# A change to a kernel

A Trainium2 kernel in raw Bass. Each change is traced through the code before it is run; then its result is given, and at the end why.

## The inputs

From the reference program:

~~~python
kernel_name = 'mk_perceiver_d1_seqx_r4_7771d5'
~~~

The reference program's inputs, by name, type and shape:

~~~text
x: float32 [64, 64, 256]
ctx_768: float32 [64, 256, 192]
L0_xattn_Wq: float32 [256, 1024]
L0_xattn_Wk: float32 [192, 1024]
L0_xattn_Wv: float32 [192, 1024]
L0_xattn_Wo: float32 [1024, 256]
L0_xattn_bo: float32 [256]
L0_attn_wq: float32 [1024, 256]
L0_attn_wk: float32 [1024, 256]
L0_attn_wv: float32 [1024, 256]
L0_attn_wo: float32 [256, 1024]
L0_ffn_router_kernel_DE: float32 [256, 8]
L0_ffn_kernel_gating_EDF: float32 [8, 256, 512]
L0_ffn_kernel_up_EDF: float32 [8, 256, 512]
L0_ffn_kernel_down_EFD: float32 [8, 512, 256]
~~~

## The kernel

This version passes the check below. Parts that the changes do not touch are left out, as marked.

~~~python
from contextlib import ExitStack
import concourse.bass as bass
from concourse import mybir
ALU = mybir.AluOpType
ACT = mybir.ActivationFunctionType
AX_X = mybir.AxisListType.X
F32 = mybir.dt.float32
F32R = mybir.dt.float32r
P = 128
HEAD = 64
FILLS = 9
EPS = 1e-5
MASKED = -1e30
DMA = 16
def wait(eng, sem, value):
    if isinstance(value, int) and value <= 0:
        return
    eng.wait_ge(sem, value)
def f32(ap):
    return ap.bitcast(F32)
def split_hi_act(nc, hi, src, scale=None):
    if scale is None:
        return nc.scalar.copy(hi, src)
    return nc.scalar.mul(hi, src, scale)
def round_pool(nc, hi, src, zero):
    return nc.gpsimd.tensor_tensor(hi, src, zero[:].to_broadcast(list(src.shape)), ALU.add)
def split_lo_dve(nc, lo, src, hi, scale=None):
    if scale is None:
        return nc.vector.tensor_tensor(lo, src, f32(hi), ALU.subtract)
    return nc.vector.scalar_tensor_tensor(out=lo, in0=src, scalar=scale, in1=f32(hi),
                                          op0=ALU.mult, op1=ALU.subtract)
# ... lines 32 to 37 left out
def layer_kernel(nc, x, ctx_t, wq, wk, wv, wo, bo, sq, sk, sv, so, router, w_gate, w_up, w_down, out):
    NTOK, D = x.shape
    TILES = NTOK // P
    DC = D // P
    _, C, TJ = ctx_t.shape
    J = TJ // 2
    REM = C - P
    E = wq.shape[1]
    PAIRS = E // P
    GROUPS = TILES // 2
    STEPS = TILES * PAIRS
    EXPERTS, _, F = w_gate.shape
    FC = F // P
    HALF = 512
    SCALE = HEAD ** -0.5
    assert REM == HEAD and DC == 2 and PAIRS == 8 and HALF == 2 * J and E == 2 * HALF
    with ExitStack() as root:
        def sem(name):
            return root.enter_context(nc.semaphore(name))
        def sbuf(stack, name, shape, dt=F32):
            return stack.enter_context(nc.sbuf_tensor(name, shape, dt))
        def psum(stack, name, shape=(P, HALF)):
            return stack.enter_context(nc.psum_tensor(name, list(shape), F32))
        x_sb = sbuf(root, "x_sb", [P, TILES, D])
        ident = sbuf(root, "ident", [P, P])
# ... lines 63 to 96 stand in the diff
            return dict(
                stats=sbuf(stack, f"ln_stats_{phase}", [P, 2, 6]),
                mv=sbuf(stack, f"ln_mv_{phase}", [P, 2, 2]),
                veps=sbuf(stack, f"ln_veps_{phase}", [P, 2]),
                rstd=sbuf(stack, f"ln_rstd_{phase}", [P, 2]),
                xn=sbuf(stack, f"ln_xn_{phase}", [P, 2, D]),
                gate=sbuf(stack, f"ln_gate_{phase}", [P, 1]), s_gate=sem(f"ln_gate_done_{phase}"),
                s_stats=sem(f"ln_stats_done_{phase}"), s_mv=sem(f"ln_mv_done_{phase}"),
                s_veps=sem(f"ln_veps_done_{phase}"), s_rstd=sem(f"ln_rstd_done_{phase}"),
                s_xn=sem(f"ln_xn_done_{phase}"))
        def ln_stats(dve, ln, g):
            wait(dve, ln["s_xn"], 2 * g)
            for u in range(2):
                nc.vector.bn_stats(ln["stats"][:, u, :], x_sb[:, 2 * g + u, :]).then_inc(ln["s_stats"], 1)
# ... lines 111 to 120 left out
        def ln_apply(dve, ln, g):
            dve.wait_ge(ln["s_rstd"], g + 1)
            for u in range(2):
                nc.vector.tensor_scalar(ln["xn"][:, u, :], x_sb[:, 2 * g + u, :], ln["mv"][:, u, 0:1],
                                        ln["rstd"][:, u:u + 1], ALU.subtract, ALU.mult).then_inc(ln["s_xn"], 1)
        SLOT_TILES = 2 * TILES + 2 * EXPERTS + 1
        assert SLOT_TILES % FILLS == 0
# ... lines 128 to 144 stand in the diff
                nc.gpsimd.memset(ident[:], 0.0).then_inc(s_const, 1)
                nc.gpsimd.memset(mask[:], 0.0).then_inc(s_const, 1)
                nc.gpsimd.memset(neg_half[:], -0.5).then_inc(s_const, 1)
                nc.gpsimd.memset(zero[:], 0.0).then_inc(s_const, 1)
                pool.wait_ge(s_const, 5)
                nc.gpsimd.affine_select(out=ident[:], in_=ident[:], compare_op=ALU.not_equal, fill=1.0, base=0,
                                        pattern=[[-1, P]], channel_multiplier=1).then_inc(s_const, 1)
                nc.gpsimd.affine_select(out=mask[:], in_=mask[:], compare_op=ALU.is_ge, fill=MASKED, base=0,
                                        pattern=[[0, 4], [-1, P]], channel_multiplier=1).then_inc(s_const, 1)
                pool.wait_ge(s_const, 7)
                nc.gpsimd.memset(mask[HEAD:P, :, 0:HEAD], MASKED).then_inc(s_const, 1)
                pool.wait_ge(s_const, 8)
        with ExitStack() as ph:
            bo_b = sbuf(ph, "bo_b", [P, D])
            wq_hi, wq_lo = pair_of(ph, "wq", DC * E)
# ... lines 160 to 173 stand in the diff
            cx_rem = sbuf(ph, "cx_rem", [P, 2, HALF], F32R)
            qbd_hi = sbuf(ph, "qbd_hi", [P, PAIRS, 4, P], F32R)
# ... lines 176 to 178 left out
            v_sb = sbuf(ph, "v_sb", [P, 4, E])
            p_sb = sbuf(ph, "p_sb", [P, 4, HALF])
            pt_sb = sbuf(ph, "pt_sb", [P, 2, HALF])
            ot_hi = sbuf(ph, "ot_hi", [P, PAIRS, P], F32R)
            ot_lo = sbuf(ph, "ot_lo", [P, PAIRS, P], F32R)
            xt_hi = sbuf(ph, "xt_hi", [P, DC, 2 * P], F32R)
            xt_lo = sbuf(ph, "xt_lo", [P, DC, 2 * P], F32R)
            nmax = sbuf(ph, "nmax", [P, 4, 2])
# ... lines 187 to 192 stand in the diff
            t_ps = psum(ph, "t_ps")
            o_ps = psum(ph, "o_ps")
            m_ps = psum(ph, "m_ps")
            y_ps = psum(ph, "y_ps")
            s_bo = sem("x_bo_loaded")
# ... lines 198 to 202 left out
            q_mm, q_hi_done, q_done = sem("x_q_mm"), sem("x_q_hi"), sem("x_q_split")
# ... lines 204 to 210 left out
            def run_tiles(eng, tile):
                for u in range(2):
                    tile(u, u, first=(u == 0), last=False, look=True)
                with eng.Fori(1, GROUPS - 1) as g:
                    for u in range(2):
                        tile(2 * g + u, u, first=False, last=False, look=True)
                for u in range(2):
                    tile(TILES - 2 + u, u, first=False, last=(u == 1), look=False)
                tile(TILES, 0, first=False, last=False, look=False, drain=True)
# ... lines 220 to 234 stand in the diff
            @block.gpsimd
            def _(pool):
                nc.gpsimd.memset(f32(qbd_hi[:]), 0.0).then_inc(s_zero, 1)
                nc.gpsimd.memset(f32(qbd_lo[:]), 0.0).then_inc(s_zero, 1)
                def split_part(t, u, part):
                    raw = ctx_raw[:, u]
                    if part == 0:
                        pool.wait_ge(s_raw[u], 3 * DMA * (t // 2 + 1))
# ... lines 243 to 250 left out
                def tile(t, u, first, last, look, drain=False):
                    for p in range(PAIRS):
# ... lines 253 to 262 left out
                        if p == 6 and not first:
                            pool.wait_ge(y_added, t)
                            if isinstance(t, int) and t == 1:
                                pool.wait_ge(s_bo, DMA)
# ... lines 267 to 273 left out
            def _(pe):
                def project_q(m, pair):
                    wait(pe, q_done, m)
                    c = slice(pair * P, (pair + 1) * P)
                    three_pass(pe, m_ps[:, 0:2 * P], [
                        x for d in range(DC) for x in hi_lo(wq_hi[:, d * E:][:, c], wq_lo[:, d * E:][:, c],
                                                            xt_hi[:, d, :], xt_lo[:, d, :])]).then_inc(q_mm, 1)
                def turn_x(g):
                    pe.wait_ge(ln["s_xn"], 2 * g + 2)
                    wait(pe, q_done, PAIRS * g)
                    for d in range(DC):
                        for u in range(2):
                            mm = pe.transpose(m_ps[:, (2 * d + u) * P:(2 * d + u + 1) * P],
                                              ln["xn"][:, u, d * P:(d + 1) * P], ident[:])
                    mm.then_inc(xt_mm, 1)
                def tile(t, u, first, last, look, drain=False):
                    for p in range(PAIRS):
# ... lines 291 to 296 stand in the diff
                            wait(pe, k_lo_done, n)
                            c0, c1 = slice(p * P, (p + 1) * P), slice(E + p * P, E + (p + 1) * P)
                            three_pass(pe, k_ps[:], hi_lo(wk_hi[:, c0], wk_lo[:, c0], cx_hi[:, u, :], cx_lo[:, u, :]) + [
                                (wk_hi[:, c1], cx_rem[:, u, :]), (wk_lo[:, c1], cx_rem[:, u, :])]).then_inc(k_mm, 1)
                        if (not first if p < LAG_S else cur):
                            q, uq = (p - 1) % PAIRS, (u if p else 1 - u)
# ... lines 303 to 308 stand in the diff
                                mm = three_pass(pe, s_ps[1 - w][:, keys], hi_lo(
# ... lines 310 to 315 stand in the diff
                            project_q(PAIRS * (t // 2 + 1) + p - 1, p - 1)
                        if u == 0 and p == 0 and not first and cur:
                            project_q(PAIRS * (t // 2) + PAIRS - 1, PAIRS - 1)
                        if cur:
                            jt, half = p % 4, p // 4
                            wait(pe, v_done, n)
                            rows = slice(jt * P, (jt + 1) * P)
                            c0 = slice(half * HALF, (half + 1) * HALF)
                            c1 = slice(E + half * HALF, E + (half + 1) * HALF)
                            three_pass(pe, v_ps[:], hi_lo(cx_hi[:, u, rows], cx_lo[:, u, rows], wv_hi[:, c0], wv_lo[:, c0]) + [
                                (cx_rem[:, u, rows], wv_hi[:, c1]), (cx_rem[:, u, rows], wv_lo[:, c1])]).then_inc(v_mm, 1)
# ... lines 327 to 333 left out
                        if (not first if p < LAG_PV else cur):
# ... lines 335 to 339 left out
                            for b in range(2):
                                for j in range(2):
                                    k = 2 * b + j
                                    mm = pe.matmul(o_ps[:, (2 * w + b) * P:(2 * w + b + 1) * P],
                                                   v_sb[:, k, q * P:(q + 1) * P], pt_sb[:, w, k * P:(k + 1) * P],
# ... lines 345 to 362 stand in the diff
                return (ps[r, 0:2 * P].rearrange("p (b q) -> p b q", b=4), qbd[r, pair, :, h * HEAD:(h + 1) * HEAD])
            def diag(h, w):
# ... lines 365 to 370 left out
            def _(act):
                def q_hi(m, pair, used):
                    act.wait_ge(q_mm, m + 1)
                    wait(act, s_mm, used)
                    for h in range(2):
                        src, dst = heads(m_ps, qbd_hi, pair, h)
                        split_hi_act(nc, dst, src, SCALE).then_inc(q_hi_done, 1)
                def xt_hi_copy(g):
                    act.wait_ge(xt_mm, g + 1)
                    wait(act, q_mm, PAIRS * g)
                    split_hi_act(nc, xt_hi[:].rearrange("p d t -> p (d t)"), m_ps[:]).then_inc(xt_hi_done, 1)
                def tile(t, u, first, last, look, drain=False):
                    for p in range(PAIRS):
                        n = PAIRS * t + p
                        cur, w = not drain, p % 2
                        if cur:
                            act.wait_ge(k_mm, n + 1)
                            wait(act, s_mm, n - 1)
                            split_hi_act(nc, kt_hi[:, w, :], k_ps[:]).then_inc(k_hi_done, 1)
# ... lines 390 to 401 stand in the diff
                            q_hi(PAIRS * (t // 2) + PAIRS - 1, PAIRS - 1, n)
# ... lines 403 to 408 stand in the diff
                            if p >= LAG_PV:
# ... lines 410 to 421 stand in the diff
                def q_lo(m, pair):
                    dve.wait_ge(q_hi_done, 2 * m + 2)
                    for h in range(2):
                        src, dst = heads(m_ps, qbd_lo, pair, h)
                        _, hi = heads(m_ps, qbd_hi, pair, h)
                        lo = split_lo_dve(nc, dst, src, hi, SCALE)
                    lo.then_inc(q_done, 1)
                def xt_lo_copy(g):
                    dve.wait_ge(xt_hi_done, g + 1)
                    split_lo_dve(nc, xt_lo[:].rearrange("p d t -> p (d t)"), m_ps[:],
                                 xt_hi[:].rearrange("p d t -> p (d t)")).then_inc(xt_done, 1)
                def tile(t, u, first, last, look, drain=False):
                    for p in range(PAIRS):
                        n = PAIRS * t + p
                        cur, w = not drain, p % 2
                        if cur:
                            dve.wait_ge(k_hi_done, n + 1)
                            split_lo_dve(nc, kt_lo[:, w, :], k_ps[:], kt_hi[:, w, :]).then_inc(k_lo_done, 1)
                        if (not first if p < LAG_S else cur):
# ... lines 441 to 446 stand in the diff
                            q_lo(PAIRS * (t // 2) + PAIRS - 1, PAIRS - 1)
                        if (not first if p < LAG_T else cur):
                            dve.wait_ge(t_mm, n - 2)
                            wait(dve, pv_mm, n - 4)
                            nc.vector.tensor_copy(pt_sb[:, 1 - w, :], t_ps[:]).then_inc(t_done, 1)
# ... lines 452 to 454 left out
                        if w == 1 and (not first if p < LAG_PV else cur):
                            dve.wait_ge(ot_hi_done, PAIRS * t + p - 3)
                            q = (p - 4) % PAIRS
                            for h in range(2):
                                lo = split_lo_dve(nc, ot_part(ot_lo, h, q), diag(h, w), ot_part(ot_hi, h, q))
                            lo.then_inc(ot_done, 1)
                        if p == 5 and not first:
                            dve.wait_ge(y_mm, t)
                            nc.vector.tensor_tensor(x_sb[:, t - 1, :], y_ps[:, 0:D], x_sb[:, t - 1, :],
# ... lines 464 to 471 stand in the diff
                            wait(dve, xt_mm, t // 2 + 1)
                            ln_apply(dve, ln, t // 2 + 1)
# ... lines 474 to 495 stand in the diff
            qt_lo = sbuf(ph, "sqt_lo", [P, 2, 2 * P], F32R)
            kbd_hi = sbuf(ph, "skbd_hi", [P, 2, 2, 2, P], F32R)
            kbd_lo = sbuf(ph, "skbd_lo", [P, 2, 2, 2, P], F32R)
            v_sb = sbuf(ph, "sv_sb", [P, 2, E])
            sm_sb = sbuf(ph, "sm_sb", [P, 2, HALF])
            p_sb = sbuf(ph, "sp_sb", [P, 4, HALF])
            pt_sb = sbuf(ph, "spt_sb", [P, 2, HALF])
            ot_hi = sbuf(ph, "sot_hi", [P, PAIRS, 2 * P], F32R)
            ot_lo = sbuf(ph, "sot_lo", [P, PAIRS, 2 * P], F32R)
            nmax = sbuf(ph, "snmax", [P, 4, 4])
# ... lines 506 to 511 stand in the diff
            t_ps = psum(ph, "st_ps")
# ... lines 513 to 524 left out
            def run_groups(eng, group):
                for g in range(2):
                    group(g, g, first=(g == 0), look=True, look2=True)
                with eng.Fori(1, GROUPS // 2 - 1) as i:
                    for x in range(2):
                        group(2 * i + x, x, first=False, look=True, look2=True)
                for x in range(2):
# ... lines 532 to 537 stand in the diff
                nc.gpsimd.memset(f32(kbd_lo[:]), 0.0).then_inc(s_zero, 1)
                def group(g, x, first, look, look2=False, drain=False):
                    for p in range(PAIRS):
                        n = PAIRS * g + p
                        if p == 7 and look2:
                            ln_rstd(pool, ln, g + 2)
                        if (not first if p < LAG_NORM else not drain):
                            pool.wait_ge(rinv_done, n - 2)
                            prob = p_sb[:, (p - 3) % 4, :].rearrange("p (k j) -> p k j", k=4)
                            inv = rinv[:, (p - 3) % 4, :].unsqueeze(2).to_broadcast([P, 4, P])
                            nc.gpsimd.tensor_tensor(prob, prob, inv, ALU.mult).then_inc(norm_done, 1)
                for g in range(2):
                    ln_rstd(pool, ln, g)
                run_groups(pool, group)
            @block.tensor
            def _(pe):
                def turn_x(g):
                    pe.wait_ge(ln["s_xn"], 2 * g + 2)
                    wait(pe, v_done, 4 * g - 2)
                    for d in range(DC):
                        for u in range(2):
                            mm = pe.transpose(v_ps[:, (2 * d + u) * P:(2 * d + u + 1) * P],
                                              ln["xn"][:, u, d * P:(d + 1) * P], ident[:])
                    mm.then_inc(xt_mm, 1)
                def group(g, x, first, look, look2=False, drain=False):
                    for p in range(PAIRS):
                        n = PAIRS * g + p
# ... lines 565 to 570 stand in the diff
                                mm = three_pass(pe, qk_ps[w][:, i * 2 * P:(i + 1) * 2 * P], [
                                    o for d in range(DC) for o in hi_lo(
                                        hi[:, d * E + p * P:d * E + (p + 1) * P], lo[:, d * E + p * P:d * E + (p + 1) * P],
# ... lines 574 to 593 left out
                        if (not first if p < LAG_PV else cur):
# ... lines 595 to 600 left out
                            for u in range(2):
                                for h in range(2):
                                    k = 2 * u + h
                                    mm = pe.matmul(o_ps[h * HEAD:(h + 1) * HEAD, (2 * w2 + u) * P:(2 * w2 + u + 1) * P],
                                                   v_sb[:, u, q * P + h * HEAD:q * P + (h + 1) * HEAD],
                                                   pt_sb[:, w2, k * P:(k + 1) * P], start=True, stop=True)
                            mm.then_inc(pv_mm, 1)
                        if cur and w == 0:
# ... lines 609 to 614 stand in the diff
                                o for d in range(DC) for o in hi_lo(
                                    xt_hi[:, x, d, rows], xt_lo[:, x, d, rows],
                                    wv_hi[:, d * E + half * HALF:d * E + (half + 1) * HALF],
# ... lines 618 to 623 stand in the diff
                            for u in range(2):
                                tok = slice(u * P, (u + 1) * P)
# ... lines 626 to 638 left out
            def _(act):
                def xt_hi_copy(g, x):
                    act.wait_ge(xt_mm, g + 1)
                    wait(act, v_mm, 4 * (g - 1))
                    split_hi_act(nc, xt_hi[:, x].rearrange("p d t -> p (d t)"), v_ps[:]).then_inc(xt_hi_done, 1)
                def group(g, x, first, look, look2=False, drain=False):
                    for p in range(PAIRS):
                        n = PAIRS * g + p
                        cur, w = not drain, p % 2
                        if cur:
                            act.wait_ge(qk_mm, n + 1)
                            wait(act, s_mm, n - 1)
                            split_hi_act(nc, qt_hi[:, w, :], qk_ps[w][:, 0:2 * P], SCALE).then_inc(qk_hi_done, 1)
                            for h in range(2):
                                src, dst = k_part(kbd_hi, w, h)
                                split_hi_act(nc, dst, src).then_inc(qk_hi_done, 1)
                        if (not first if p < LAG_EXP else cur):
# ... lines 656 to 671 stand in the diff
                            act.wait_ge(pv_mm, n - 4)
                            if p >= LAG_PV:
                                wait(act, y_mm, g)
# ... lines 675 to 680 stand in the diff
            def _(dve):
                def xt_lo_copy(g, x):
                    dve.wait_ge(xt_hi_done, g + 1)
                    split_lo_dve(nc, xt_lo[:, x].rearrange("p d t -> p (d t)"), v_ps[:],
                                 xt_hi[:, x].rearrange("p d t -> p (d t)")).then_inc(xt_done, 1)
                def group(g, x, first, look, look2=False, drain=False):
                    for p in range(PAIRS):
                        n = PAIRS * g + p
                        cur, w = not drain, p % 2
                        if cur:
                            dve.wait_ge(qk_hi_done, 3 * n + 3)
                            split_lo_dve(nc, qt_lo[:, w, :], qk_ps[w][:, 0:2 * P], qt_hi[:, w, :], SCALE)
                            for h in range(2):
                                src, dst = k_part(kbd_lo, w, h)
                                lo = split_lo_dve(nc, dst, src, k_part(kbd_hi, w, h)[1])
                            lo.then_inc(qk_done, 1)
# ... lines 697 to 699 left out
                        if (not first if p < LAG_S else cur):
# ... lines 701 to 705 left out
                            nc.vector.tensor_reduce(nmax[:, (p - 1) % 4, :], sm_sb[:, 1 - w, :].rearrange("p (k j) -> p k j", k=4),
                                                    AX_X, ALU.max, negate=True).then_inc(max_done, 1)
                        if (not first if p < LAG_T else cur):
# ... lines 709 to 714 stand in the diff
                            q = (p - 5) % PAIRS
                            dve.wait_ge(ot_hi_done, PAIRS // 2 * g + (p - 4) // 2)
                            split_lo_dve(nc, ot_lo[:, q - 1:q + 1, :].rearrange("p a t -> p (a t)"), o_ps[:],
# ... lines 718 to 726 left out
                            ln_stats(dve, ln, g + 2)
                ln_stats(dve, ln, 0)
# ... lines 729 to 734 stand in the diff
    _, TILES, D = x_sb.shape
    DC = D // P
    GROUPS = TILES // 2
    EXPERTS, _, F = w_gate.shape
# ... lines 739 to 743 left out
    with ExitStack() as ph:
# ... lines 745 to 748 left out
        with ExitStack() as rt:
# ... lines 750 to 782 left out
            s_router, s_rz, s_rh, s_rl, s_const = sem("f_router"), sem("f_rz"), sem("f_rh"), sem("f_rl"), sem("f_const")
# ... lines 784 to 790 left out
            block = rt.enter_context(nc.Block())
            @block.sync
            def _(sp):
                sp.dma_start(r_raw[:], router.rearrange("(c p) e -> p c e", p=P)).then_inc(s_router, DMA)
                sp.wait_ge(s_router, DMA)
            @block.gpsimd
            def _(pool):
                nc.gpsimd.memset(half_pow[:], -0.5).then_inc(s_const, 1)
                nc.gpsimd.memset(f32(r_hi[:]), 0.0).then_inc(s_rz, 1)
                nc.gpsimd.memset(f32(r_lo[:]), 0.0).then_inc(s_rz, 1)
                pool.wait_ge(s_const, 1)
                pool.wait_ge(s_veps, 1)
                nc.gpsimd.tensor_tensor(rstd[:], veps[:], half_pow[:], ALU.pow).then_inc(s_rstd, 1)
                for e in range(EXPERTS):
                    nc.gpsimd.memset(rank[:, :, e:e + 1], float(EXPERTS - e)).then_inc(s_const, 1)
                nc.gpsimd.memset(ones[:], 1.0).then_inc(s_const, 1)
                pool.wait_ge(s_const, EXPERTS + 2)
                nc.gpsimd.affine_select(out=before[:], in_=ones[:], compare_op=ALU.is_gt, fill=0.0, base=0,
                                        pattern=[[1, P]], channel_multiplier=-1).then_inc(s_const, 1)
                pool.wait_ge(s_slots, 2)
                pool.wait_ge(s_fill, FILLS * DMA)
                for t in range(TILES):
                    for k in range(2):
                        pool.indirect_dma_start(
                            out=slots, out_offset=bass.IndirectOffsetOnAxis(ap=slot[k][:, t:t + 1], axis=0),
                            in_=xn_sb[:, t, :], in_offset=None).then_inc(s_scattered, DMA)
                pool.wait_ge(s_scattered, 2 * TILES * DMA)
            @block.tensor
            def _(pe):
                def turn_x(g):
                    pe.wait_ge(s_xn, 2 * g + 2)
                    wait(pe, xt_l, g - 1)
                    for d in range(DC):
                        for u in range(2):
                            mm = pe.transpose(xt_ps[g % 2][:, (2 * d + u) * P:(2 * d + u + 1) * P],
                                              xn_sb[:, 2 * g + u, d * P:(d + 1) * P], ident[:])
                    mm.then_inc(xt_mm, 1)
# ... lines 828 to 848 left out
                pe.wait_ge(s_const, EXPERTS + 3)
# ... lines 850 to 854 left out
            def _(act):
                act.wait_ge(s_router, DMA)
                act.wait_ge(s_rz, 2)
                nc.scalar.copy(r_hi[:, :, 0:EXPERTS], r_raw[:]).then_inc(s_rh, 1)
                for i in range(GROUPS + 1):
                    if i < GROUPS:
                        act.wait_ge(xt_mm, i + 1)
                        wait(act, lt_mm, i - 1)
                        split_hi_act(nc, xt_hi[:, i % 2].rearrange("p d t -> p (d t)"), xt_ps[i % 2][:]).then_inc(xt_h, 1)
# ... lines 864 to 873 left out
            def _(dve):
# ... lines 875 to 988 left out
            def _(sp):
                total = tile_count(sp)
                sp.dma_start(xs_sb[:], slots[0:P, :]).then_inc(s_xs, DMA)
                with sp.Fori(1, total + 1) as i:
                    sp.wait_ge(xt_mm, i)
                    sp.dma_start(xs_sb[:], slots[rows(i), :]).then_inc(s_xs, DMA)
                sp.wait_ge(s_xs, DMA * total + DMA)
                sp.sem_inc(s_ended, 1)
# ... lines 997 to 1016 left out
                def turn_x(i):
                    pe.wait_ge(s_xs, DMA * i + DMA)
                    wait(pe, xt_l, i)
                    for d in range(DC):
                        mm = pe.transpose(xt_ps[:, d * P:(d + 1) * P], xs_sb[:, d * P:(d + 1) * P], ident[:])
                    mm.then_inc(xt_mm, 1)
# ... lines 1023 to 1096 left out
                def xt_lo_copy(i):
                    dve.wait_ge(xt_h, i + 1)
                    split_lo_dve(nc, xt_lo[:], xt_ps[:, 0:D], xt_hi[:]).then_inc(xt_l, 1)
# ... lines 1100 to 1121 left out
        block = ph.enter_context(nc.Block())
        @block.gpsimd
        def _(pool):
            for t in range(TILES):
                wait(pool, s_sum, t - BUFS + 1)
                for k in range(2):
                    pool.indirect_dma_start(
                        out=y_sb[:, t % BUFS, k, :], out_offset=None, in_=slots,
                        in_offset=bass.IndirectOffsetOnAxis(ap=slot[k][:, t:t + 1], axis=0)).then_inc(s_y[t % BUFS], DMA)
        @block.vector
        def _(dve):
            def add(t, k):
                return nc.vector.scalar_tensor_tensor(
                    out=x_sb[:, t, :], in0=y_sb[:, t % BUFS, k, :], scalar=gate[k][:, t:t + 1], in1=x_sb[:, t, :],
                    op0=ALU.mult, op1=ALU.add)
            for t in range(TILES):
                dve.wait_ge(s_y[t % BUFS], 2 * DMA * (t // BUFS + 1))
                add(t, 0).then_inc(s_half, 1)
                dve.wait_ge(s_half, t + 1)
                add(t, 1).then_inc(s_sum, 1)
        @block.sync
        def _(sp):
            dram = out.rearrange("(t p) d -> p t d", p=P)
            for t in range(0, TILES, STORE):
                sp.wait_ge(s_sum, t + STORE)
                sp.dma_start(dram[:, t:t + STORE, :], x_sb[:, t:t + STORE, :]).then_inc(s_out, DMA)
            sp.wait_ge(s_out, TILES // STORE * DMA)
def kernel(**inputs):
# ... lines 1150 to 1154 left out
    B, S, D = x.shape
    _, J, C = a["ctx_768"].shape
# ... lines 1157 to 1177 left out
~~~

## The check

Each version is built for the chip and then run in the instruction-level simulator with its race detector on. The run must end, and the outputs must be finite and agree with the reference within bounds. A version can fail by a data race, a semaphore race, a deadlock, NaN or inf, wrong values, a read of memory that it has not written, or a refusal by the build. The simulator fills memory that was never written with NaN and refuses most reads of bytes that still belong to an earlier tile.

## Change 1, to the kernel above

~~~diff
--- before.py
+++ after.py
@@ -63,34 +63,29 @@
         mask = sbuf(root, "mask", [P, 4, P])
         neg_half = sbuf(root, "neg_half", [P, 2])
         zero = sbuf(root, "zero", [P, 1])
-        def load_weights(phase, jobs):
-            with ExitStack() as st:
-                stage = sbuf(st, f"stage_{phase}", [P, 2, 2048])
-                loaded = [sem(f"w_loaded_{phase}_{i}") for i in range(2)]
-                his = sem(f"w_hi_{phase}")
-                los = sem(f"w_lo_{phase}")
-                block = st.enter_context(nc.Block())
-                @block.sync
-                def _(sp):
-                    for n, (dmas, cols, hi, lo) in enumerate(jobs):
-                        wait(sp, los, n - 1)
-                        for (r0, r1, c0, c1, src) in dmas:
-                            dst = stage[r0:r1, n % 2, c0:c1]
-                            if len(src.shape) == 3:
-                                dst = dst.rearrange("p (c n) -> p c n", c=src.shape[1])
-                            sp.dma_start(dst, src).then_inc(loaded[n % 2], DMA)
-                def arrived(n):
-                    return DMA * sum(len(jobs[m][0]) for m in range(n % 2, n + 1, 2))
-                @block.scalar
-                def _(act):
-                    for n, (dmas, cols, hi, lo) in enumerate(jobs):
-                        act.wait_ge(loaded[n % 2], arrived(n))
-                        split_hi_act(nc, hi, stage[:, n % 2, 0:cols]).then_inc(his, 1)
-                @block.vector
-                def _(dve):
-                    for n, (dmas, cols, hi, lo) in enumerate(jobs):
-                        dve.wait_ge(his, n + 1)
-                        split_lo_dve(nc, lo, stage[:, n % 2, 0:cols], hi).then_inc(los, 1)
+        class Weights:
+            def __init__(self, phase, jobs):
+                self.jobs = jobs
+                self.loaded = [sem(f"w_loaded_{phase}_{i}") for i in range(len(jobs))]
+                self.his, self.los = sem(f"w_hi_{phase}"), sem(f"w_lo_{phase}")
+            def load(self, sp, n):
+                for dst, src in self.jobs[n][0]:
+                    sp.dma_start(dst, src).then_inc(self.loaded[n], DMA)
+            def split_hi(self, act, n):
+                dmas, stage, hi, lo = self.jobs[n]
+                act.wait_ge(self.loaded[n], DMA * len(dmas))
+                split_hi_act(nc, hi, stage).then_inc(self.his, 1)
+            def split_lo(self, dve, n):
+                dmas, stage, hi, lo = self.jobs[n]
+                dve.wait_ge(self.his, n + 1)
+                split_lo_dve(nc, lo, stage, hi).then_inc(self.los, 1)
+            def wait_split(self, eng, jobs):
+                eng.wait_ge(self.los, jobs)
+        def plain_jobs(w, hi, lo, stages):
+            w = w.rearrange("(c p) n -> p c n", p=P)
+            half = w.shape[1] // 2
+            return [([(st.rearrange("p (c n) -> p c n", c=half), w[:, i * half:(i + 1) * half, :])], st,
+                     hi[:, i * E:(i + 1) * E], lo[:, i * E:(i + 1) * E]) for i, st in enumerate(stages)]
         def pair_of(stack, name, cols):
             return (sbuf(stack, name + "_hi", [P, cols], F32R), sbuf(stack, name + "_lo", [P, cols], F32R))
         def ln_buffers(stack, phase):
@@ -128,17 +123,11 @@
         slots = nc.dram_tensor("slots", (SLOT_TILES * P, D), F32, kind="Internal").ap()
         blank = sbuf(root, "blank", [P, D])
         s_fill = sem("slots_filled")
-        s_x = sem("x_loaded")
+        s_x = [sem("x_first_loaded"), sem("x_rest_loaded")]
+        X_FIRST = 4
+        x_dram = x.rearrange("(t p) d -> p t d", p=P)
         s_const = sem("const_ready")
         with nc.Block() as block:
-            @block.sync
-            def _(sp):
-                sp.dma_start(x_sb[:], x.rearrange("(t p) d -> p t d", p=P)).then_inc(s_x, DMA)
-                sp.wait_ge(s_x, DMA)
-                sp.wait_ge(s_const, 1)
-                for n in range(FILLS):
-                    fill = slots.rearrange("(n t p) d -> n p t d", n=FILLS, p=P)[n]
-                    sp.dma_start(fill, blank[:].unsqueeze(1).to_broadcast([P, SLOT_TILES // FILLS, D])).then_inc(s_fill, DMA)
             @block.gpsimd
             def _(pool):
                 nc.gpsimd.memset(blank[:], 0.0).then_inc(s_const, 1)
@@ -160,14 +149,6 @@
             wk_hi, wk_lo = pair_of(ph, "wk", 2 * E)
             wv_hi, wv_lo = pair_of(ph, "wv", 2 * E)
             wo_hi, wo_lo = pair_of(ph, "wo", PAIRS * D)
-            def rows_192(w):
-                return [(0, P, 0, E, w[0:P, :]), (0, REM, E, 2 * E, w[P:C, :]), (REM, P, E, 2 * E, w[P:C, :])]
-            load_weights("x", [
-                ([(0, P, 0, DC * E, wq.rearrange("(c p) n -> p c n", p=P))], DC * E, wq_hi[:], wq_lo[:]),
-                (rows_192(wk), 2 * E, wk_hi[:], wk_lo[:]),
-                (rows_192(wv), 2 * E, wv_hi[:], wv_lo[:]),
-                ([(0, P, 0, PAIRS * D, wo.rearrange("(c p) n -> p c n", p=P))], PAIRS * D, wo_hi[:], wo_lo[:]),
-            ])
             ctx_raw = sbuf(ph, "ctx_raw", [P, 2, 2, HALF])
             cx_hi = sbuf(ph, "cx_hi", [P, 2, HALF], F32R)
             cx_lo = sbuf(ph, "cx_lo", [P, 2, HALF], F32R)
@@ -187,6 +168,16 @@
             rsum = sbuf(ph, "rsum", [P, 4, 2])
             rinv = sbuf(ph, "rinv", [P, 4, 2])
             ln = ln_buffers(ph, "x")
+            def jobs_192(w, hi, lo, stages):
+                return [([(stages[0], w[0:P, :])], stages[0], hi[:, 0:E], lo[:, 0:E]),
+                        ([(stages[1][0:REM], w[P:C, :]), (stages[1][REM:P], w[P:C, :])], stages[1],
+                         hi[:, E:2 * E], lo[:, E:2 * E])]
+            p_flat = p_sb[:].rearrange("p k j -> p (k j)")
+            weights = Weights("x", plain_jobs(wq, wq_hi, wq_lo, [v_sb[:, i, :] for i in range(2)])
+                              + jobs_192(wk, wk_hi, wk_lo, [v_sb[:, i, :] for i in range(2, 4)])
+                              + jobs_192(wv, wv_hi, wv_lo, [p_flat[:, i * E:(i + 1) * E] for i in range(2)])
+                              + plain_jobs(wo, wo_hi, wo_lo, [b.rearrange("p k j -> p (k j)") for b in (pt_sb[:], ctx_raw[:, 1])]))
+            Q_SPLIT, K_SPLIT, V_SPLIT, O_SPLIT = 2, 4, 6, 8
             k_ps = psum(ph, "k_ps")
             v_ps = psum(ph, "v_ps")
             s_ps = [psum(ph, f"s_ps{i}") for i in range(2)]
@@ -220,15 +211,25 @@
             block = ph.enter_context(nc.Block())
             @block.sync
             def _(sp):
-                sp.dma_start(bo_b[:], bo.partition_broadcast(P)).then_inc(s_bo, DMA)
                 def load(t, u):
                     wait(sp, s_ctx, 3 * (t - 1))
                     wait(sp, s_rem, t - 1)
                     sp.dma_start(ctx_raw[:, u, 0, :], ctx_t[t, 0:P, :]).then_inc(s_raw[u], DMA)
                     sp.dma_start(ctx_raw[0:REM, u, 1, :], ctx_t[t, P:C, :]).then_inc(s_raw[u], DMA)
                     sp.dma_start(ctx_raw[REM:P, u, 1, :], ctx_t[t, P:C, :]).then_inc(s_raw[u], DMA)
-                for t in range(2):
-                    load(t, t)
+                sp.dma_start(x_sb[:, 0:X_FIRST, :], x_dram[:, 0:X_FIRST, :]).then_inc(s_x[0], DMA)
+                for n in range(Q_SPLIT):
+                    weights.load(sp, n)
+                load(0, 0)
+                for n in range(Q_SPLIT, O_SPLIT):
+                    weights.load(sp, n)
+                weights.wait_split(sp, O_SPLIT)
+                load(1, 1)
+                sp.dma_start(x_sb[:, X_FIRST:, :], x_dram[:, X_FIRST:, :]).then_inc(s_x[1], DMA)
+                sp.dma_start(bo_b[:], bo.partition_broadcast(P)).then_inc(s_bo, DMA)
+                for n in range(FILLS):
+                    fill = slots.rearrange("(n t p) d -> n p t d", n=FILLS, p=P)[n]
+                    sp.dma_start(fill, blank[:].unsqueeze(1).to_broadcast([P, SLOT_TILES // FILLS, D])).then_inc(s_fill, DMA)
                 with sp.Fori(1, GROUPS) as g:
                     for u in range(2):
                         load(2 * g + u, u)
@@ -291,6 +292,8 @@
                         n = PAIRS * t + p
                         cur, w = not drain, p % 2
                         if cur:
+                            if p == 0 and first:
+                                weights.wait_split(pe, K_SPLIT)
                             if p == 0:
                                 pe.wait_ge(s_ctx, 3 * t + 3)
                                 pe.wait_ge(s_rem, t + 1)
@@ -303,6 +306,8 @@
                             wait(pe, k_lo_done, n)
                             if not drain:
                                 wait(pe, q_done, PAIRS * (t // 2) + p if p else 0)
+                                if p == 0 and u == 1 and isinstance(t, int) and look:
+                                    pe.wait_ge(q_done, PAIRS)
                             wait(pe, exp_done, n - 2)
                             for b in range(2):
                                 keys = slice(b * J, (b + 1) * J)
@@ -310,6 +315,12 @@
                                     qbd_hi[:, q, 2 * uq + b, :], qbd_lo[:, q, 2 * uq + b, :],
                                     kt_hi[:, 1 - w, keys], kt_lo[:, 1 - w, keys]))
                             mm.then_inc(s_mm, 1)
+                        if first:
+                            project_q(p, p)
+                            if p == 0:
+                                weights.wait_split(pe, V_SPLIT)
+                        if p == 0 and u == 1 and isinstance(t, int) and look:
+                            turn_x(1)
                         if u == 1 and p and look:
                             if p == 1:
                                 pe.wait_ge(xt_done, t // 2 + 2)
@@ -345,18 +356,19 @@
                                                    start=(j == 0), stop=(j == 1))
                             mm.then_inc(pv_mm, 1)
                         if p == 4 and not first:
+                            if isinstance(t, int) and t == 1:
+                                weights.wait_split(pe, O_SPLIT)
                             pe.wait_ge(ot_done, PAIRS // 2 * t)
                             wait(pe, y_added, t - 1)
                             three_pass(pe, y_ps[:, 0:D], [
                                 x for q in range(PAIRS) for x in hi_lo(
                                     ot_hi[:, q, :], ot_lo[:, q, :], wo_hi[:, q * D:(q + 1) * D],
                                     wo_lo[:, q * D:(q + 1) * D])]).then_inc(y_mm, 1)
-                        if p == 4 and u == 0 and look:
+                        if p == 4 and u == 0 and look and not first:
                             turn_x(t // 2 + 1)
                 turn_x(0)
+                weights.wait_split(pe, Q_SPLIT)
                 pe.wait_ge(xt_done, 1)
-                for pair in range(PAIRS):
-                    project_q(pair, pair)
                 run_tiles(pe, tile)
             def heads(ps, qbd, pair, h):
                 r = slice(h * HEAD, (h + 1) * HEAD)
@@ -390,12 +402,24 @@
                         if (not first if p < LAG_S else cur):
                             act.wait_ge(max_done, n)
                             wait(act, t_mm, n - 4)
+                            if first and p == 1:
+                                weights.wait_split(act, V_SPLIT)
                             k = (p - 1) % 4
                             for b in range(2):
                                 ex = nc.scalar.activation(p_sb[:, k, b * J:(b + 1) * J], s_ps[1 - w][:, b * J:(b + 1) * J],
                                                           ACT.Exp, bias=nmax[:, k, b:b + 1], scale=1.0,
                                                           accum_out=rsum[:, k, b:b + 1])
                             ex.then_inc(exp_done, 1)
+                        if first:
+                            q_hi(p, p, 0)
+                            if p == 0:
+                                weights.split_hi(act, K_SPLIT)
+                                weights.split_hi(act, K_SPLIT + 1)
+                            if p == 2:
+                                weights.split_hi(act, V_SPLIT)
+                                weights.split_hi(act, V_SPLIT + 1)
+                        if p == 0 and u == 1 and isinstance(t, int) and look:
+                            xt_hi_copy(1)
                         if u == 1 and p and look:
                             q_hi(PAIRS * (t // 2 + 1) + p - 1, p - 1, n)
                         if u == 0 and p == 0 and not first and cur:
@@ -403,6 +427,8 @@
                         if cur:
                             act.wait_ge(v_mm, n + 1)
                             wait(act, pv_mm, PAIRS * t - (4 if p < 4 else 0))
+                            if first and p == 0:
+                                weights.wait_split(act, K_SPLIT)
                             nc.scalar.copy(v_sb[:, p % 4, p // 4 * HALF:(p // 4 + 1) * HALF], v_ps[:]).then_inc(v_done, 1)
                         if w == 1 and (not first if p < LAG_PV else cur):
                             act.wait_ge(pv_mm, n - 3)
@@ -410,12 +436,12 @@
                                 wait(act, y_mm, t)
                             for h in range(2):
                                 split_hi_act(nc, ot_part(ot_hi, h, (p - 4) % PAIRS), diag(h, w)).then_inc(ot_hi_done, 1)
-                        if p == 4 and u == 0 and look:
+                        if p == 4 and u == 0 and look and not first:
                             xt_hi_copy(t // 2 + 1)
                 xt_hi_copy(0)
+                for n in range(K_SPLIT):
+                    weights.split_hi(act, n)
                 act.wait_ge(s_zero, 2)
-                for pair in range(PAIRS):
-                    q_hi(pair, pair, 0)
                 run_tiles(act, tile)
             @block.vector
             def _(dve):
@@ -441,6 +467,16 @@
                             dve.wait_ge(s_mm, n)
                             nc.vector.tensor_reduce(nmax[:, (p - 1) % 4, :], s_ps[1 - w][:].rearrange("p (b j) -> p b j", b=2),
                                                     AX_X, ALU.max, negate=True).then_inc(max_done, 1)
+                        if first:
+                            q_lo(p, p)
+                            if p == 0:
+                                weights.split_lo(dve, K_SPLIT)
+                                weights.split_lo(dve, K_SPLIT + 1)
+                            if p == 2:
+                                weights.split_lo(dve, V_SPLIT)
+                                weights.split_lo(dve, V_SPLIT + 1)
+                        if p == 0 and u == 1 and isinstance(t, int) and look:
+                            xt_lo_copy(1)
                         if u == 1 and p and look:
                             q_lo(PAIRS * (t // 2 + 1) + p - 1, p - 1)
                         if u == 0 and p == 0 and not first and cur:
@@ -464,8 +500,10 @@
                                                     ALU.add).then_inc(y_added, 1)
                         if p == 6 and not last and not drain:
                             rem_lo(t + 1, 1 - u)
-                        if p == 4 and u == 0 and look:
+                        if p == 4 and u == 0 and look and not first:
                             xt_lo_copy(t // 2 + 1)
+                        if p == 7 and u == 1 and isinstance(t, int) and look:
+                            dve.wait_ge(s_x[1], DMA)
                         if p == 0 and u == 0 and look:
                             ln_stats(dve, ln, t // 2 + 1)
                         if p == 2 and u == 0 and look:
@@ -474,22 +512,22 @@
                 def rem_lo(t, u):
                     dve.wait_ge(s_ctx, 3 * t + 2)
                     split_lo_dve(nc, cx_rem[REM:P, u, :], ctx_raw[REM:P, u, 1, :], cx_rem[REM:P, u, :]).then_inc(s_rem, 1)
+                dve.wait_ge(s_x[0], DMA)
                 ln_stats(dve, ln, 0)
                 ln_apply(dve, ln, 0)
+                xt_lo_copy(0)
+                for n in range(Q_SPLIT):
+                    weights.split_lo(dve, n)
                 rem_lo(0, 0)
-                xt_lo_copy(0)
+                for n in range(Q_SPLIT, K_SPLIT):
+                    weights.split_lo(dve, n)
                 dve.wait_ge(s_zero, 2)
-                for pair in range(PAIRS):
-                    q_lo(pair, pair)
                 run_tiles(dve, tile)
         with ExitStack() as ph:
             wq_hi, wq_lo = pair_of(ph, "sq", DC * E)
             wk_hi, wk_lo = pair_of(ph, "sk", DC * E)
             wv_hi, wv_lo = pair_of(ph, "sv", DC * E)
             wo_hi, wo_lo = pair_of(ph, "so", PAIRS * D)
-            load_weights("s", [([(0, P, 0, 2048, w.rearrange("(c p) n -> p c n", p=P))], 2048, hi[:], lo[:])
-                               for w, hi, lo in ((sq, wq_hi, wq_lo), (sk, wk_hi, wk_lo),
-                                                 (sv, wv_hi, wv_lo), (so, wo_hi, wo_lo))])
             xt_hi = sbuf(ph, "sxt_hi", [P, 2, DC, 2 * P], F32R)
             xt_lo = sbuf(ph, "sxt_lo", [P, 2, DC, 2 * P], F32R)
             qt_hi = sbuf(ph, "sqt_hi", [P, 2, 2 * P], F32R)
@@ -506,6 +544,14 @@
             rsum = sbuf(ph, "srsum", [P, 4, 4])
             rinv = sbuf(ph, "srinv", [P, 4, 4])
             ln = ln_buffers(ph, "s")
+            stage = sbuf(ph, "s_stage", [P, 2 * E])
+            p_flat = p_sb[:].rearrange("p k j -> p (k j)")
+            flat_halves = lambda a: [a[:, i * E:(i + 1) * E] for i in range(2)]
+            weights = Weights("s", plain_jobs(sq, wq_hi, wq_lo, flat_halves(p_flat))
+                              + plain_jobs(sk, wk_hi, wk_lo, [b[:].rearrange("p k j -> p (k j)") for b in (sm_sb, pt_sb)])
+                              + plain_jobs(sv, wv_hi, wv_lo, [v_sb[:, i, :] for i in range(2)])
+                              + plain_jobs(so, wo_hi, wo_lo, flat_halves(stage[:])))
+            Q_SPLIT, K_SPLIT, V_SPLIT, O_SPLIT = 2, 4, 6, 8
             qk_ps = [psum(ph, f"sqk_ps{i}") for i in range(2)]
             v_ps = psum(ph, "sv_ps")
             s_ps = [psum(ph, f"ss_ps{i}") for i in range(2)]
@@ -532,6 +578,10 @@
                     group(GROUPS - 2 + x, x, first=False, look=(x == 0))
                 group(GROUPS, 0, first=False, look=False, drain=True)
             block = ph.enter_context(nc.Block())
+            @block.sync
+            def _(sp):
+                for n in range(O_SPLIT):
+                    weights.load(sp, n)
             @block.gpsimd
             def _(pool):
                 nc.gpsimd.memset(f32(kbd_hi[:]), 0.0).then_inc(s_zero, 1)
@@ -565,6 +615,8 @@
                         cur, w = not drain, p % 2
                         if cur:
                             if p == 0:
+                                if first:
+                                    weights.wait_split(pe, K_SPLIT)
                                 pe.wait_ge(xt_done, g + 1)
                             wait(pe, qk_done, n - 1)
                             for i, (hi, lo) in enumerate(((wq_hi, wq_lo), (wk_hi, wk_lo))):
@@ -609,6 +661,8 @@
                             half, u = p // 4, p // 2 % 2
                             rows = slice(u * P, (u + 1) * P)
                             wait(pe, v_done, 4 * g + p // 2)
+                            if p == 0 and first:
+                                weights.wait_split(pe, V_SPLIT)
                             if p == 4 and look:
                                 pe.wait_ge(xt_done, g + 2)
                             three_pass(pe, v_ps[:], [
@@ -618,6 +672,8 @@
                                     wv_lo[:, d * E + half * HALF:d * E + (half + 1) * HALF])]).then_inc(v_mm, 1)
                         if w == 1 and (cur if p > LAG_PV + 1 else not first):
                             r = (p - 7) % PAIRS // 2
+                            if first:
+                                weights.wait_split(pe, O_SPLIT)
                             pe.wait_ge(ot_done, PAIRS // 2 * g + (p - 7) // 2 + 1)
                             if r == 0:
                                 wait(pe, y_added, g)
@@ -656,16 +712,23 @@
                             act.wait_ge(max_done, n - 1)
                             wait(act, t_mm, n - 5)
                             s = (p - 2) % 4
+                            if first and p == 2:
+                                weights.wait_split(act, Q_SPLIT)
                             for k in range(4):
                                 ex = nc.scalar.activation(p_sb[:, s, k * P:(k + 1) * P], sm_sb[:, w, k * P:(k + 1) * P],
                                                           ACT.Exp, bias=nmax[:, s, k:k + 1], scale=1.0,
                                                           accum_out=rsum[:, s, k:k + 1])
                             ex.then_inc(exp_done, 1)
+                        if first and p in (0, 3):
+                            for i in range(2):
+                                weights.split_hi(act, (K_SPLIT if p == 0 else V_SPLIT) + i)
                         if p == 3 and look:
                             xt_hi_copy(g + 1, 1 - x)
                         if cur and w == 0:
                             act.wait_ge(v_mm, 4 * g + p // 2 + 1)
                             wait(act, pv_mm, PAIRS * g - (4 if p < 4 else 0))
+                            if first and p == 0:
+                                weights.wait_split(act, V_SPLIT)
                             nc.scalar.copy(v_sb[:, p // 2 % 2, p // 4 * HALF:(p // 4 + 1) * HALF], v_ps[:]).then_inc(v_done, 1)
                         if w == 0 and (not first if p < LAG_PV else cur):
                             q = (p - 5) % PAIRS
@@ -675,6 +738,8 @@
                             split_hi_act(nc, ot_hi[:, q - 1:q + 1, :].rearrange("p a t -> p (a t)"),
                                          o_ps[:]).then_inc(ot_hi_done, 1)
                 xt_hi_copy(0, 0)
+                for n in range(K_SPLIT):
+                    weights.split_hi(act, n)
                 act.wait_ge(s_zero, 2)
                 run_groups(act, group)
             @block.vector
@@ -709,6 +774,9 @@
                             dve.wait_ge(t_mm, n - 3)
                             wait(dve, pv_mm, n - 5)
                             nc.vector.tensor_copy(pt_sb[:, w, :], t_ps[:]).then_inc(t_done, 1)
+                        if first and p in (0, 3):
+                            for i in range(2):
+                                weights.split_lo(dve, (K_SPLIT if p == 0 else V_SPLIT) + i)
                         if p == 3 and look:
                             xt_lo_copy(g + 1, 1 - x)
                         if w == 0 and (not first if p < LAG_PV else cur):
@@ -729,6 +797,8 @@
                 ln_apply(dve, ln, 0)
                 xt_lo_copy(0, 0)
                 ln_stats(dve, ln, 1)
+                for n in range(K_SPLIT):
+                    weights.split_lo(dve, n)
                 run_groups(dve, group)
         moe(nc, root, sem, sbuf, psum, x_sb, ident, router, w_gate, w_up, w_down, slots, s_fill, out)
 def moe(nc, root, sem, sbuf, psum, x_sb, ident, router, w_gate, w_up, w_down, slots, s_fill, out):
~~~

### Trace

1. Hunks in order.
   - `load_weights` (a block of its own, with a shared `stage`) goes. `Weights` (one `loaded` semaphore per job, plus `his` and `los`) and `plain_jobs` come.
   - The sync block loading `x_sb` and filling `slots` goes. `s_x` becomes two semaphores, `X_FIRST = 4`.
   - Cross phase: weights are staged in `v_sb`, `p_sb`, `pt_sb` and `ctx_raw[:, 1]`. Sync issues x, weights, ctx, bo and fills.
   - PE, ACT and DVE: the eight q projections move into tile 0. `turn_x(1)` and its copies move from tile 0 p=4 to tile 1 p=0. `wait_split` and `s_x[1]` waits are added.
   - Self phase: staging in `p_sb`, `sm_sb`, `pt_sb`, `v_sb` and a new `s_stage`. A sync block is added, with splits at p=0 and p=3.

2. Shapes. `wq` viewed as p c n is [128, 2, 1024], so half=1, and the stage `v_sb[:, i, :]` of 1024 columns becomes [128,1,1024]. `wo` is [128, 8, 256], half=4, and a 1024-column stage gives [128,4,256]; `hi[:, i*E:(i+1)*E]` is exactly those four chunks. `p_flat` has 2048 columns, two halves. `pt_sb` and `ctx_raw[:, 1]` are [128,2,512], 1024 each. `jobs_192` puts `w[P:C]` in rows 0:64 and 64:128 of columns E:2E, as `rows_192` did. The operands of `split_hi_act` and `split_lo_dve` stay SBUF float32 in and F32R out, legal as before.

3. Space. The cross phase gains no buffer. The self phase gains 8 KiB. Its printed large buffers are weights 64, xt 8, qt 4, kbd 8, v 8, sm 4, p 8, pt 4, ot 16, xn 2 and stage 8, about 134 KiB. The width of `x_sb` depends on the token count; the cross phase, which already fits, has a similar 64 of weights plus 32 for qbd, 16 for `v_sb` and its other buffers, about 167 KiB in all, so it is the larger. Semaphores rise by 13 against the 256 on the core, of which some are reserved; the full count is not printed.

4. Split counts. ACT runs 0..3, then 4,5 (p=0), then 6,7 (p=2). DVE runs 0,1, `rem_lo`, 2,3, then 4,5 and 6,7. Both ascend, so `his >= n+1` names job n, and `los >= k` means jobs below k are read by both engines. The two-DMA jobs wait for 32, the full total. This respects the Trainium skill's DMA page, where only the full increment proves arrival.

5. Is `v_sb` overwritten while it is a stage? The first write is ACT's copy at p=0, after `weights.wait_split(act, K_SPLIT)`, los>=4. Jobs 0..3 are all of `v_sb`.

6. Is `p_sb` overwritten early? Exp at tile 0 p=1 follows `wait_split(act, V_SPLIT)`, los>=6. DVE makes 5 and 6 at p=0, and ACT made their his at p=0, so no cycle forms.

7. `pt_sb` stages wo job 6. DVE first writes it under LAG_T with `t_mm >= n - 2`, whose first meaningful trip is p=3. DVE's own `split_lo(6)` stands at p=2, and it waited his>=7, so ACT's read is over. The remaining pair is DVE read then DVE write. This pair is write-after-read, with the `k_lo` split, a reduce and `q_lo(3, 3)` of p=3 between. The reduce raises `max_done` to 3, ACT waits for that before `q_hi(3, 3, 0)` raises `q_hi_done` to 8, and `q_lo(3, 3)` waits for that 8, so the write is ordered after the reads.

8. `ctx_raw[:, 1]` stages job 7. `load(1, 1)` follows `weights.wait_split(sp, O_SPLIT)`. Pool reads this half only after `s_raw[1]` reaches 48, which only real loads raise.

9. Can that wait deadlock? los=8 needs DVE at tile 0 p=2: `k_hi_done>=3`, `s_mm>=2`, `q_hi_done>=6`, his>=8. PE at p=2 supplies k_mm 3, s_mm 2 (`k_lo_done>=2`, `q_done>=2`) and `project_q(2)` (`q_done>=2`). ACT at p=2 needs max_done 2, then does `q_hi(2)` and the splits. None needs ctx of tile 1. If Pool sits on `s_raw[1]`, DVE's `s_rstd` wait for group 1 is in `ln_apply` at the end of p=2, after the splits. Pool's preamble and ln helper lines are left out, so they are not judged.

10. Start-up. PE does `turn_x(0)`, los>=2 and xt_done>=1. ACT copies xt and then splits 0..3. DVE does x, stats, apply, xt_lo, 0,1, `rem_lo(0)`, 2,3. `load(0, 0)` has no effective wait. PE at p=0 waits los>=4, then s_ctx 3 and s_rem 1, all supplied. After `project_q(0)` PE waits los>=6. ACT reaches 4,5 after `q_hi(0)` without v_mm, and DVE follows. This closes.

11. q flow. At tile 0 p=j, scores for pair j-1 wait `q_done >= j`, made by `q_lo(j-1)`. At tile 1 p=0, pair 7 of u=0 previously had a skipped wait; now `pe.wait_ge(q_done, PAIRS)` covers it. `m_ps` alternates: `project_q(m)` waits q_done m, ACT waits q_mm m+1, DVE waits q_hi_done 2m+2. No two engines meet in the bank. The qbd memset is covered by `s_zero` before the tiles on ACT and DVE.

12. `turn_x(1)` at tile 1 p=0 waits s_xn>=4 (`ln_apply(1)`, DVE tile 0 p=2) and q_done>=8. `xt_hi_copy(1)` waits xt_mm 2 and q_mm 8. `xt_lo_copy(1)` waits xt_hi_done 2. PE at p=1 wants xt_done>=2 before `project_q(8)`. PE issues `turn_x(1)` ahead of its v projection, and ACT places the copy ahead of the v_mm>=9 wait, so the queues agree. At t=2, `ln_apply(2)` wants xt_mm>=2, already there; `turn_x(2)` at p=4 needs q_done 16, given by `project_q(15)` at p=0. In the middle loop t is not an int, so the special branch is off; in the last pair look is False, and drain has u=0.

13. x. `ln_stats(0)` reads tiles 0,1 and `ln_stats(1)` tiles 2,3: both inside X_FIRST. `ln_stats(2)` at t=2 reads 4,5, after `dve.wait_ge(s_x[1], DMA)` at tile 1 p=7. Later readers hang on DVE or on block ends. The rest load is disjoint from `x_sb[:, 0, :]`, which is updated at tile 1.

14. Removed waits. The fills lost `sp.wait_ge(s_const, 1)`, but the first block's Pool waits s_const 5 and 8, and the fills are in the later block. `s_fill` is still awaited at 9*16 before the scatters. bo is awaited at t=1 p=6, and its load depends only on los 8. PE waits O_SPLIT before its first y at t=1 p=4.

15. Self phase. `p_sb` holds sq; exp at p=2 waits Q_SPLIT. `sm_sb` holds sk; DVE writes it after scores exist, and PE waited los>=4 first. `pt_sb` is read in the preamble; PE waited los>=4 first, and its first copy waits for PE's `t_mm`. `v_sb` holds sv; ACT's copy at p=0 waits los>=6, with splits 4,5 placed before it on ACT and DVE. PE runs q/k before its V_SPLIT wait, so ACT and DVE reach p=0's splits. Jobs 6,7 split at p=3; PE wants los>=8 in the output step at w=1, far enough behind. The y condition is off for early p when first. Stage bytes reused from the cross phase are written by new DMAs after that block ended, and ACT reads them after `loaded`.

16. Weighing. No fault was found. The riskiest new access is `load(1, 1)` into the wo stage, closed by `weights.wait_split(sp, O_SPLIT)`; next comes the `pt_sb` same-engine overwrite. Unprinted Pool lines are the residual risk. The forecast is that the version passes.

Verdict before the run: it passes the check (chance of passing: 84 in 100).

### Result

The version passed the check.

## Why change 1 passed

A near version failed with a data race:

~~~text
RaceCondition: Single-core race (core 0)
WRITE(qbd_hi) without proper synchronization with prior op READ(qbd_hi) which is PE instruction #218, but this WRITE is only synchronized with PE instructions through #197.
Prior Instruction I-679 :  PE Matmult out=[dt.float32@s_ps1_set:[[512, 128], [1, 256]]] in=[dt.float32r@kt_lo_set+512:[[1024, 128], [1, 256]], dt.float32r@qbd_hi_set+3584:[[4096, 128], [1, 128]]] start_tensor_calc=False stop_tensor_calc=True tile_size=(128, 128) tile_position=(0, 0) 
[cut]
~~~

From that version to this one:

~~~diff
--- before.py
+++ after.py
@@ -307,4 +307,6 @@
                             if not drain:
                                 wait(pe, q_done, PAIRS * (t // 2) + p if p else 0)
+                                if p == 0 and u == 1 and isinstance(t, int) and look:
+                                    pe.wait_ge(q_done, PAIRS)
                             wait(pe, exp_done, n - 2)
                             for b in range(2):
~~~

The order could most easily break where PE, in tile 1 at p = 0, scores pair 7 of the first group. `wait(pe, q_done, PAIRS * (t // 2) + p if p else 0)` gets 0 there, and `wait` returns at once for 0. In the kernel before the change all eight projections preceded the tiles, and `turn_x(1)` at tile 0, p = 4 ran `wait(pe, q_done, PAIRS * g)`, that is 8, so PE had already observed them. The change projects pair 7 only at tile 0, p = 7, and moves `turn_x(1)` behind the scores of tile 1, p = 0. The added `pe.wait_ge(q_done, PAIRS)` restores the order: `q_done` reaches 8 only after `q_lo(7, 7)`, which itself waits for ACT's `q_hi`.

The near version lacks exactly that line. Its message names a PE matmul reading `qbd_hi_set+3584`, which is 7 * 512 (pair 7, `uq` = 0, b = 0), with `kt_lo_set+512` and output in `s_ps1`, which is w = 0. That is tile 1, p = 0. The unordered write is likely ACT's `q_hi(7, 7, 0)`, ordered after `project_q(7, 7)` but not with the later read. The deciding rule is in the code and the message: within this block, a read on PE of what another engine writes needs a wait that leads back to an increment made by the writer's engine at or after the write, as `q_done` 8 does through `q_hi_done`.

On a chip. No chip run of this version is shown, and a pass in the simulator leaves that open.

The trace in hindsight. Step 11 decided it: it found that the old wait is skipped at tile 1, p = 0, and quoted the new line that covers pair 7. It does not mention that `turn_x(1)` at p = 4 supplied `q_done` 8 before the change. The counts recheck: 13 more semaphores, about 134 KiB, `q_done` 8 and 16, `los` 2, 4, 6 and 8. Steps 7 and 15 rest partly on left-out lines (the lags, the writer of `sm_sb`), and step 9 leaves Pool's helper unjudged. The pass settles, for the simulator, the doubts about `pt_sb` reuse, `load(1, 1)` and the Pool lines.

To carry over. When a projection moves from before a loop into its first trip, evaluate each consumer's wait count at the first-pair boundary, where a helper may drop a count of 0. Also check whether a moved step such as `turn_x(1)` carried the wait that ordered it.
